# A change to a kernel

A Trainium2 kernel in raw Bass. Each change is traced through the code before it is run; then its result is given, and at the end why.

## The inputs

From the reference program:

~~~python
kernel_name = 'mk_adj_resnorm_d4_adj_r2_6266d7'
~~~

The reference program's inputs, by name, type and shape:

~~~text
x: float32 [64, 128, 256]
adj: float32 [128, 128]
L0_gnn_w3_w: float32 [256, 512]
L0_gnn_w3_b: float32 [256]
L0_gnn_u3_w: float32 [256, 256]
L0_gnn_u3_b: float32 [256]
L0_gnn_w4_w: float32 [256, 512]
L0_gnn_w4_b: float32 [256]
L0_gnn_w5_w: float32 [256, 512]
L0_gnn_w5_b: float32 [256]
L0_gnn_u5_w: float32 [256, 256]
L0_gnn_u5_b: float32 [256]
L1_gnn_Wq: float32 [256, 256]
L1_gnn_Wk: float32 [256, 256]
L1_gnn_Wv: float32 [256, 256]
L2_gnn_w_qkv: float32 [256, 768]
L2_gnn_w_proj: float32 [256, 256]
L2_gnn_b_proj: float32 [256]
L2_gnn_ln_gamma: float32 [256]
L2_gnn_ln_beta: float32 [256]
L3_gnn_W: float32 [256, 256]
L3_gnn_a: float32 [512, 1]
L3_gnn_beta: float32 [1]
~~~

## The kernel

This version passes the check below. Parts that the changes do not touch are left out, as marked.

~~~python
import concourse.bass as bass
from concourse import mybir
from contextlib import ExitStack
F32 = mybir.dt.float32
F16 = mybir.dt.float16
ALU = mybir.AluOpType
ACT = mybir.ActivationFunctionType
AX = mybir.AxisListType
B, N, D, H = 64, 128, 256, 8
P = 128
GB = 4
NG = B // GB
T = GB * N
KC = D // P
HD = D // H
HC = P // HD
ITERS = 3
EPS = 1e-5
# ... lines 19 to 23 left out
def gru_steps(more):
    out = []
    for it in range(ITERS):
        for s in GRU_STEPS:
# ... lines 28 to 37 stand in the diff
    t += [("score", 0), ("score", 1), ("score", 2), ("score", 3)]
    for b in range(GB):
# ... lines 40 to 63 stand in the diff
        self.per_group, self.step = per_group, step
        self.base = base
    def setup(self, eng):
        eng.sem_inc(self.sem, self.base)
    def at(self, g, k):
        return (g * self.per_group + k) * self.step + self.base
def build(nc, x, adj, w3_w, w3_b, u3_w, u3_b, w4_w, w4_b, w5_w, w5_b, u5_w, u5_b, Wq, Wk, Wv,
          w_qkv, w_proj, b_proj, ln_gamma, ln_beta, W3l, a3l, beta3l, out):
    ctx = ExitStack()
    with ctx:
        def sb(name, shape, dt=F32):
            return ctx.enter_context(nc.sbuf_tensor(name, shape, dt))
        def hilo(name, shape):
            return sb(name + "_hi", shape, F16), sb(name + "_lo", shape, F16)
        def sig(name, per_group, step=1, base=0):
            return Signal(ctx, nc, name, per_group, step, base)
# ... lines 80 to 82 left out
        half = sb("half", [P, 6 * GB])
        gru_bias = sb("gru_bias", [P, 3, KC])
# ... lines 85 to 89 left out
        WR, WZR, WH = hilo("WR", [P, KC, D]), hilo("WZR", [P, KC, D]), hilo("WH", [P, KC, D])
        UG, UH = hilo("UG", [P, KC, D]), hilo("UH", [P, KC, D])
# ... lines 92 to 96 left out
        hT = sb("hT", [P, KC, T])
        xT = sb("xT", [P, KC, T])
        hTs, hNs = hilo("hTs", [P, KC, T]), hilo("hNs", [P, GB, D])
# ... lines 100 to 110 stand in the diff
        u1 = sb("u1", [P, GB, D])
        junk = sb("junk", [P, N])
        norm2 = sb("norm2", [P, GB])
        q2s, k2s = hilo("q2s", [P, KC, T]), hilo("k2s", [P, KC, T])
        v2s = hilo("v2s", [P, GB, D])
        qst, kst = sb("qst", [3 * HD, H, T], F16), sb("kst", [3 * HD, H, T], F16)
        sm = sb("sm", [P, 2, HC * N])
        nmax = sb("nmax", [P, 2 * GB, HC])
        rsum = sb("rsum", [P, 2 * GB, HC])
        rinv = sb("rinv", [P, 2 * GB, HC])
# ... lines 121 to 139 stand in the diff
        def bank(name):
# ... lines 141 to 148 stand in the diff
        x_kept = sig("x_kept", 1)
        xT_ps, hT0 = sig("xT_ps", KC), sig("hT0", KC)
        hT_hi, hT_lo = sig("hT_hi", KC * ITERS), sig("hT_lo", KC * ITERS)
        hN_hi, hN_lo = sig("hN_hi", 2 * ITERS), sig("hN_lo", 2 * ITERS)
        a_ps, a_hi, a_lo = sig("a_ps", 6), sig("a_hi", 6), sig("a_lo", 6)
        r_ps, r_t, rh_f, rh_hi, rh_lo = (sig(n, 6) for n in ("r_ps", "r_t", "rh_f", "rh_hi", "rh_lo"))
# ... lines 155 to 164 stand in the diff
        q2_hi, q2_lo, k2_hi, k2_lo, v2_hi, v2_lo = (sig(n, 2) for n in
                                                    ("q2_hi", "q2_lo", "k2_hi", "k2_lo", "v2_hi", "v2_lo"))
        stacked = sig("stacked", 6 * HC, 16)
        sm_f, nmax_f, ex_f = sig("sm_f", 8), sig("nmax_f", 8), sig("ex_f", 8)
        pT_hi, pT_lo = sig("pT_hi", 8), sig("pT_lo", 8)
        rinv_f, o_f = sig("rinv_f", GB), sig("o_f", GB)
        oT_hi, oT_lo, proj_f = sig("oT_hi", 2), sig("oT_lo", 2), sig("proj_f", 2)
        base_f, baseo_f, y2_f = sig("base_f", 1), sig("baseo_f", 1), sig("y2_f", 1)
# ... lines 173 to 186 stand in the diff
        for b in range(GB):
            FREED["out1", b], FREED["head_out", b], FREED["h3", b] = (n2_f, b + 1), (o_f, b + 1), (h3_f, b + 1)
        for s in range(2 * GB):
# ... lines 190 to 200 stand in the diff
            eng.sem_inc(passed.sem, 1)
        stage = {}
        def staged(name, home, cols):
            stage[name] = home.rearrange("p a b -> p (a b)")[:, 0:KC * cols].rearrange("p (k d) -> p k d", k=KC)
# ... lines 205 to 212 stand in the diff
        wr_f, wzr_f, wh_f = o_n[:, 0:2, :], proj_o[:, 0:2, :], base2[:, 0:2, :]
        wa_f = sb("wa_f", [P, KC, 2])
        wa_t = ln_g[:, :, :]
# ... lines 216 to 220 left out
        WN = [(WQ2, qkv_home[:, :, 0:D], W_SCALE * HD ** -0.5), (WK2, qkv_home[:, :, D:2 * D], W_SCALE),
              (WV2, qkv_home[:, :, 2 * D:3 * D], W_SCALE), (WP2, stage["wp"], W_SCALE),
              ((WG[0][:, :, 0:D], WG[1][:, :, 0:D]), stage["wg"], W_SCALE),
              ((WG[0][:, :, D:D + 2], WG[1][:, :, D:D + 2]), wa_f, W_SCALE)]
        block = ctx.enter_context(nc.Block())
# ... lines 226 to 245 stand in the diff
            nc_dma += [(dst, src.rearrange("(k p) d -> p k d", p=P)) for dst, src in LOADS]
            nc_dma += [(qkv_home, w_qkv.rearrange("(k p) d -> p k d", p=P))]
# ... lines 248 to 253 left out
            with nc.allow_non_contiguous_dma("biases, one element per partition"):
# ... lines 255 to 257 left out
                for dst, src in nc_dma:
                    sp.dma_start(dst, src).then_inc(w_in.sem, 16)
            def load_x(g, first=False):
                if not first:
                    wait(sp, x_kept, g - 1, 1)
                    wait(sp, xT_ps, g - 1, KC)
                    wait(sp, hN_lo, g - 1, 2)
                sp.dma_start(x_in[:, :, :], x_of(g, x)).then_inc(x_loaded.sem, 16)
            def stack(g):
                for j in range(HC):
                    for dst, src, parts, lo_done in ((qst, q2s, (0, 0, 1), q2_lo), (kst, k2s, (0, 1, 0), k2_lo)):
                        if j == 0:
                            wait(sp, lo_done, g, 2)
                        for r, part in enumerate(parts):
# ... lines 272 to 289 stand in the diff
            pool.memset(ident[:, :], 0.0).then_inc(consts.sem, 1)
            pool.memset(half[:, :], -0.5).then_inc(consts.sem, 1)
            pool.wait_ge(consts.sem, 2)
            pool.affine_select(out=ident[:, :], in_=ident[:, :], compare_op=ALU.not_equal, fill=1.0, base=0,
                               pattern=[[-1, P]], channel_multiplier=1).then_inc(consts.sem, 1)
            pool.wait_ge(consts.sem, 3)
            def gru(step, it, g):
                k0 = KC * it
                h = xT if it == 0 else hT
                if step == "next_x":
                    for p in range(2):
                        ps = slice(2 * p, 2 * p + 2)
                        wait(pool, hN_hi, g + 1, p + 1)
                        pool.tensor_tensor(hNs[1][:, ps, :], x_in[:, ps, :], hNs[0][:, ps, :], ALU.subtract)\
                            .then_inc(hN_lo.sem, 1)
                    for c in range(KC):
                        wait(pool, hT_hi, g + 1, c + 1)
                        wait(pool, hT0, g + 1, c + 1)
                        pool.tensor_tensor(hTs[1][:, c, :], xT[:, c, :], hTs[0][:, c, :], ALU.subtract)\
                            .then_inc(hT_lo.sem, 1)
                if step == "gated":
                    for c in range(KC):
                        wait(pool, rh_hi, g, k0 + c + 1)
                        pool.tensor_tensor(rhs_[1][:, c, :], rh2[:, c, :], rhs_[0][:, c, :], ALU.subtract)\
                            .then_inc(rh_lo.sem, 1)
                if step == "candidate":
                    for c in range(KC):
                        wait(pool, c_t, g, k0 + c + 1)
                        pool.tensor_tensor(diff[:, c, :], cand[:, c, :], h[:, c, :], ALU.subtract)\
                            .then_inc(d_f.sem, 1)
                if step == "state" and it + 1 < ITERS:
                    for c in range(KC):
                        wait(pool, hT_hi, g, k0 + KC + c + 1)
                        pool.tensor_tensor(hTs[1][:, c, :], hT[:, c, :], hTs[0][:, c, :], ALU.subtract)\
# ... lines 324 to 335 stand in the diff
                                       vr[0][:, :, D:D + N], ALU.subtract).then_inc(rm_lo.sem, 1)
# ... lines 337 to 348 stand in the diff
                    wait(pool, h3_hi, g, 1)
                    pool.tensor_tensor(h3s[1][:, :, :], h3f[:, :, 0:D], h3s[0][:, :, :], ALU.subtract)\
                        .then_inc(h3_lo.sem, 1)
                    pool.tensor_scalar(bh[:, :, :], h3f[:, :, 0:D], beta_b[:, 0:1], 0.0, ALU.mult, ALU.add)\
                        .then_inc(bh_f.sem, 1)
                if step == "elu":
                    wait(pool, relu_f, g, 1)
                    pool.tensor_tensor(bh[:, :, :], bh[:, :, :], xs[2][:, :, :], ALU.add).then_inc(p3_f.sem, 1)
# ... lines 357 to 360 left out
        def _(pe):
            def mm3(dst, lhsT, rhs, first, last, again=False):
                pe.matmul(dst, lhsT[0], rhs[0], start=first, stop=False, skip_group_check=again)
                pe.matmul(dst, lhsT[0], rhs[1], start=False, stop=False, skip_group_check=again)
                return pe.matmul(dst, lhsT[1], rhs[0], start=False, stop=last, skip_group_check=again)
            def pair(t, *idx):
                return t[0][idx], t[1][idx]
            def project(dst, w, c, act, first, last, again=False):
                for k in range(KC):
                    r = mm3(dst, pair(w, slice(None), k, slice(c * P, (c + 1) * P)), pair(act, slice(None), k),
                            first and k == 0, last and k == KC - 1, again)
                return r
# ... lines 373 to 399 left out
            def gru(step, it, g):
                k0 = KC * it
# ... lines 402 to 408 stand in the diff
                        r.then_inc(xT_ps.sem, 1)
                if step == "spread":
                    if it == 0 and not (isinstance(g, int) and g == 0):
                        wait(pe, y0, g - 1, 2)
                    wait(pe, hN_lo, g, k0 + 2)
# ... lines 414 to 420 left out
                if step == "keep":
                    wait(pe, hT_lo, g, k0 + 2)
                    for c in range(KC):
                        project(SG[c][:, :], UG, c, hTs, True, False)
                if step == "reset":
                    wait(pe, a_lo, g, k0 + 2)
                    for c in range(KC):
# ... lines 428 to 434 stand in the diff
                        project(SG[c][:, :], WZR, c, aTs, False, True, again=True).then_inc(z_ps.sem, 1)
# ... lines 436 to 442 stand in the diff
                    for c in range(KC):
                        wait(pe, h_new, g, k0 + c + 1)
                        for b in range(GB):
                            r = pe.transpose(SA[b // 2][:, (b % 2) * D + c * P:(b % 2) * D + (c + 1) * P],
                                             hT[:, c, b * N:(b + 1) * N], ident[:, :])
# ... lines 448 to 459 stand in the diff
                free_bank(step, k, g)
# ... lines 461 to 467 stand in the diff
                    wait(pe, x_lo, g, 2 if step == "q1T" else 4)
                    r = project(t[:, :], dict(q1T=WQK, q2T=WQ2, k2T=WK2)[step], k, xTs, True, True)
# ... lines 470 to 508 left out
                elif step == "proj":
                    wait(pe, oT_lo, g, 2)
                    for b in range(2):
                        bb = 2 * k + b
                        for kk in range(KC):
# ... lines 514 to 522 stand in the diff
                    for b in range(GB):
                        r = pe.transpose(t[:, b * N:(b + 1) * N],
                                         h3f[:, b, D + 1:D + 2].broadcast_to([P, P]), ident[:, :])
                elif step == "attT":
                    wait(pe, eex_f, g, 1)
                    for b in range(GB):
                        r = pe.transpose(t[:, b * N:(b + 1) * N], eex[:, b * N:(b + 1) * N], ident[:, :])
                elif step == "out3":
                    wait(pe, a3_lo, g, 1)
                    wait(pe, h3_lo, g, 1)
# ... lines 533 to 539 stand in the diff
            def scaled(dst, src_, scale, done):
                act.activation(dst, src_, ACT.Copy, scale=scale).then_inc(done.sem, 1)
            for i, (dst, _, scale, cols) in enumerate(WT):
# ... lines 543 to 552 left out
            def gru(step, it, g):
                k0 = KC * it
                if step == "next_x":
                    if not (isinstance(g, int) and g == -1):
                        wait(act, a_ps, g, KC * ITERS)
# ... lines 558 to 561 left out
                    for c in range(KC):
                        wait(act, xT_ps, g + 1, c + 1)
                        act.activation(hTs[0][:, c, :], SA[c][:, :], ACT.Copy).then_inc(hT_hi.sem, 1)
                    for c in range(KC):
                        act.activation(xT[:, c, :], SA[c][:, :], ACT.Copy).then_inc(hT0.sem, 1)
# ... lines 567 to 570 left out
                if step == "spread":
                    for c in range(KC):
                        wait(act, a_ps, g, k0 + c + 1)
                        scaled(aTs[0][:, c, :], SA[c][:, :], 1 / ADJ_SCALE, a_hi)
                if step == "reset":
                    for c in range(KC):
                        wait(act, r_ps, g, k0 + c + 1)
                        act.activation(t_reset[:, c, :], SG[c][:, :], ACT.Tanh, bias=gru_bias[:, 0, c:c + 1],
                                       scale=0.5 / W_SCALE).then_inc(r_t.sem, 1)
                if step == "update":
                    for c in range(KC):
                        wait(act, z_ps, g, k0 + c + 1)
                        act.activation(t_update[:, c, :], SG[c][:, :], ACT.Tanh, bias=gru_bias[:, 1, c:c + 1],
                                       scale=0.5 / W_SCALE).then_inc(z_t.sem, 1)
# ... lines 585 to 591 stand in the diff
                        wait(act, h_new, g, k0 + c + 1)
                        act.activation(hTs[0][:, c, :], hT[:, c, :], ACT.Copy).then_inc(hT_hi.sem, 1)
                if step == "nodes" and it + 1 < ITERS:
                    for p in range(2):
                        wait(act, hN_ps, g, k0 + p + 1)
                        act.activation(hNs[0][:, 2 * p:2 * p + 2, :], SA[p][:, :].rearrange("p (b d) -> p b d", b=2),
                                       ACT.Copy).then_inc(hN_hi.sem, 1)
            def tail(step, k, g):
                if step in ("head_out", "proj", "out3"):
                    return
                if (step, k) in TILE:
                    t = tile(step, k)
# ... lines 604 to 611 stand in the diff
                    scaled(vr[0][:, pairs, 0:D], t[:, :].rearrange("p (b d) -> p b d", b=2), 1 / W_SCALE, v1_hi)
                elif step == "rel":
                    wait(act, rm_f, g, 1)
                    scaled(vr[0][:, :, D:D + N], rm[:, :].rearrange("p (b n) -> p b n", b=GB), 1.0, rm_hi)
                elif step == "out1":
                    act.activation(u1[:, k, :], t[:, 0:D], ACT.Copy).then_inc(u1_f.sem, 1)
# ... lines 618 to 623 left out
                elif step == "score":
                    wait(act, nmax_f, g, k + 1)
                    for j in range(HC):
                        r = act.activation(ex[:, k % 4, j * N:(j + 1) * N], sm[:, k % 2, j * N:(j + 1) * N], ACT.Exp,
                                           bias=nmax[:, k, j:j + 1], accum_out=rsum[:, k, j:j + 1])
# ... lines 629 to 637 left out
                elif step == "edge":
                    wait(act, h3_f, g, GB)
                    for b in range(GB):
                        r = act.activation(presum[:, b * N:(b + 1) * N], t[:, b * N:(b + 1) * N], ACT.Identity,
                                           bias=h3f[:, b, D:D + 1])
                    r.then_inc(presum_f.sem, 1)
                elif step == "edge_soft":
                    wait(act, enmax_f, g, 1)
                    for b in range(GB):
                        r = act.activation(eex[:, b * N:(b + 1) * N], edge[:, b * N:(b + 1) * N], ACT.Exp,
                                           bias=enmax[:, b:b + 1], accum_out=ersum[:, b:b + 1])
# ... lines 649 to 651 left out
                elif step == "elu":
                    wait(act, g3_f, g, GB)
                    act.activation(bh[:, :, :], g3[:, :, :], ACT.Relu).then_inc(relu_f.sem, 1)
                    wait(act, m3_f, g, 1)
                    act.activation(e3[:, :, :], m3[:, :, :], ACT.Exp).then_inc(e3_f.sem, 1)
            run_all(act, "act", gru, tail)
        @block.vector
        def _(dve):
# ... lines 660 to 666 stand in the diff
                nonlocal count
                count += 1
# ... lines 669 to 683 left out
                prepared(dve.tensor_tensor(wa_t[:, 2 * i:2 * i + 2, :], stage["wg"],
                                           a_bc[:, i:i + 1, :].broadcast_to([P, KC, D]), ALU.mult))
# ... lines 686 to 699 left out
            def gru(step, it, g):
                k0 = KC * it
                h = xT if it == 0 else hT
                if step == "spread":
                    for c in range(KC):
# ... lines 705 to 710 stand in the diff
                                                 op0=ALU.add, op1=ALU.mult).then_inc(rh_f.sem, 1)
                        wait(dve, rh_f, g, k0 + c + 1)
                        dve.tensor_copy(rhs_[0][:, c, :], rh2[:, c, :]).then_inc(rh_hi.sem, 1)
                if step == "blend":
# ... lines 715 to 724 stand in the diff
                        ps = slice(2 * p, 2 * p + 2)
                        t = SA[p][:, :].rearrange("p (b d) -> p b d", b=2)
                        if it + 1 < ITERS:
                            wait(dve, hN_hi, g, k0 + 2 + p + 1)
                            dve.tensor_tensor(hNs[1][:, ps, :], t, hNs[0][:, ps, :], ALU.subtract)\
                                .then_inc(hN_lo.sem, 1)
                        else:
# ... lines 732 to 760 stand in the diff
                    wait(dve, q1_hi, g, k + 1)
                    low(q1s[1][:, k, :], t[:, :], 1 / W_SCALE, q1s[0][:, k, :], q1_lo)
# ... lines 763 to 779 left out
                elif step == "mix1":
                    wait(dve, rn_f, g, 1)
                    for b in range(GB):
                        dve.scalar_tensor_tensor(out=y[:, b, :], in0=u1[:, b, :], scalar=rstd[:, 5, b:b + 1],
                                                 in1=xs[0][:, b, :], op0=ALU.mult, op1=ALU.add).then_inc(y1_f.sem, 1)
# ... lines 785 to 811 left out
                elif step == "head_out":
# ... lines 813 to 817 left out
                    dve.tensor_tensor(o_n[:, k, :].rearrange("p (h d) -> p h d", h=H),
                                      t[:, 0:D].rearrange("p (h d) -> p h d", h=H), ri, ALU.mult).then_inc(o_f.sem, 1)
                elif step == "oT":
# ... lines 821 to 835 stand in the diff
                elif step == "edge_soft":
                    wait(dve, presum_f, g, 1)
                    ev = edge[:, :].rearrange("p (b m) -> p b m", b=GB)
                    ab = adj_n[:, :].rearrange("p (a n) -> p a n", a=1).broadcast_to([P, GB, N])
                    dve.scalar_tensor_tensor(out=edge[:, :], in0=presum[:, :], scalar=SLOPE, in1=presum[:, :],
                                             op0=ALU.mult, op1=ALU.max).then_inc(edge_f.sem, 1)
                    wait(dve, edge_f, g, 1)
                    dve.tensor_tensor(ev, ev, ab, ALU.mult).then_inc(edge_f.sem, 1)
# ... lines 844 to 846 left out
                elif step == "attT":
                    wait(dve, eex_f, g, 1)
                    dve.reciprocal(erinv[:, :], ersum[:, :]).then_inc(erinv_f.sem, 1)
                    wait(dve, a3_hi, g, 1)
                    low(aT3[1][:, :, :], t[:, :].rearrange("p (b n) -> p b n", b=GB), 1.0, aT3[0][:, :, :], a3_lo)
                elif step == "out3":
# ... lines 853 to 855 left out
                    for b in range(2):
                        bb = 2 * k + b
                        dve.scalar_tensor_tensor(out=g3[:, bb, :], in0=t[:, b * D:(b + 1) * D],
                                                 scalar=erinv[:, bb:bb + 1], in1=bh[:, bb, :],
                                                 op0=ALU.mult, op1=ALU.add).then_inc(g3_f.sem, 1)
                elif step == "elu":
                    wait(dve, g3_f, g, GB)
# ... lines 863 to 869 stand in the diff
        'L0_gnn_w5_w', 'L0_gnn_w5_b', 'L0_gnn_u5_w', 'L0_gnn_u5_b', 'L1_gnn_Wq', 'L1_gnn_Wk', 'L1_gnn_Wv',
        'L2_gnn_w_qkv', 'L2_gnn_w_proj', 'L2_gnn_b_proj', 'L2_gnn_ln_gamma', 'L2_gnn_ln_beta',
        'L3_gnn_W', 'L3_gnn_a', 'L3_gnn_beta']
def kernel(**inputs):
# ... lines 874 to 879 left out
    for name in _INS:
        a = _np.ascontiguousarray(inputs[name])
        arrays[f"in_{name}"] = a
        args.append(nc.dram_tensor(f"in_{name}", a.shape, _mybir.dt.from_np(a.dtype), kind="ExternalInput").ap())
    args.append(nc.dram_tensor("out_x", (B, N, D), F32, kind="ExternalOutput").ap())
# ... lines 885 to 887 left out
~~~

## The check

Each version is built for the chip and then run in the instruction-level simulator with its race detector on. The run must end, and the outputs must be finite and agree with the reference within bounds. A version can fail by a data race, a semaphore race, a deadlock, NaN or inf, wrong values, a read of memory that it has not written, or a refusal by the build. The simulator fills memory that was never written with NaN and refuses most reads of bytes that still belong to an earlier tile.

## Change 1, to the kernel above

~~~diff
--- before.py
+++ after.py
@@ -28,10 +28,10 @@
             out.append(("gru", s, it))
             if s == "fresh" and it == 0:
                 out.append(("gru", "x_keep", it))
-            if s == "gated" and it == ITERS - 1 and more:
+            if s == "candidate" and it == ITERS - 1 and more:
                 out.append(("gru", "next_x", it))
     return out
-def tail_steps():
+def att_steps():
     t = [("ln", 0), ("ln_out", 0), ("x1T", 0), ("x1T", 1), ("q1T", 0), ("q1T", 1), ("v1", 0), ("v1", 1), ("rel", 0)]
     t += [("out1", b) for b in range(GB)] + [("mix1", 0), ("ln", 1), ("ln_out", 1)]
     t += [("x2T", 0), ("x2T", 1), ("q2T", 0), ("q2T", 1), ("k2T", 0), ("k2T", 1), ("v2", 0), ("v2", 1)]
@@ -40,24 +40,25 @@
         t += [("probT", 2 * b), ("probT", 2 * b + 1), ("head_out", b)]
         if b + 2 < GB:
             t += [("score", 2 * b + 4), ("score", 2 * b + 5)]
-    t += [("oT", 0), ("oT", 1), ("proj", 0), ("proj", 1), ("ln", 2), ("ln_out", 2), ("mix2", 0), ("ln", 3), ("ln_out", 3)]
-    t += [("x3T", 0), ("x3T", 1)] + [("h3", b) for b in range(GB)]
+    t += [("oT", 0), ("oT", 1), ("proj", 0), ("proj", 1)]
+    return [("att",) + s for s in t]
+def end_steps():
+    t = [("ln", 2), ("ln_out", 2), ("mix2", 0), ("ln", 3), ("ln_out", 3), ("x3T", 0), ("x3T", 1)]
+    t += [("h3", b) for b in range(GB)]
     t += [("edge", 0), ("edge_soft", 0), ("attT", 0), ("out3", 0), ("out3", 1), ("elu", 0), ("ln", 4), ("ln_out", 4)]
-    return [("tail",) + s for s in t]
+    return [("end",) + s for s in t]
 NO_TILE = ("ln", "ln_out", "mix1", "mix2", "edge_soft", "elu")
-PE_TILES = [s[1:] for s in tail_steps() if s[1] not in NO_TILE]
-GRU_N = len(gru_steps(True))
-MERGE = {e: [round(len(tail_steps()) * (i + 1) / GRU_N) for i in range(GRU_N)]
-         for e in ("pe", "act", "dve", "pool")}
-def body_order(engine, more=True):
-    tail, out, taken = tail_steps(), [], 0
-    full = gru_steps(True)
-    for s, n in zip(full, MERGE[engine]):
-        if more or s[1] != "next_x":
-            out.append(s)
-        out += tail[taken:n]
-        taken = max(taken, n)
-    return out + tail[taken:]
+ATT_TILES = [s[1:] for s in att_steps() if s[1] not in NO_TILE]
+END_TILES = [s[1:] for s in end_steps() if s[1] not in NO_TILE]
+def _default():
+    n = dict(g=len(gru_steps(True)), a=len(att_steps()), e=len(end_steps()))
+    return "".join(c for _, c in sorted([((i + 0.5) / n[c], c) for c in "age" for i in range(n[c])]))
+MERGE = {e: _default() for e in ("pe", "act", "dve", "pool")}
+def body_order(engine, streams):
+    steps = {"g": gru_steps(True), "a": att_steps(), "e": end_steps()}
+    out = [steps[c].pop(0) for c in MERGE[engine]]
+    assert not any(steps.values())
+    return [s for s in out if s[0] in streams]
 class Signal:
     def __init__(self, ctx, nc, name, per_group, step=1, base=0):
         self.sem = ctx.enter_context(nc.semaphore(name))
@@ -100,11 +101,12 @@
         aTs, rhs_ = hilo("aTs", [P, KC, T]), hilo("rhTs", [P, KC, T])
         t_reset, t_update = sb("t_reset", [P, KC, T]), sb("t_update", [P, KC, T])
         cand, rh2 = sb("cand", [P, KC, T]), sb("rh2", [P, KC, T])
-        diff, step_ = sb("diff", [P, KC, T]), sb("step", [P, KC, T])
+        diff = sb("diff", [P, KC, T])
         gru_out = rh2[:, :, :].rearrange("p c t -> p (c t)").rearrange("p (b d) -> p b d", b=GB)
         y = sb("y", [P, GB, D])
-        xs = [sb("x1", [P, GB, D]), sb("x2", [P, GB, D]), sb("x3", [P, GB, D]), sb("x4", [P, GB, D])]
-        xTs = hilo("xTs", [P, KC, T])
+        y_end = sb("y_end", [P, GB, D])
+        xs = [sb("x1", [P, GB, D]), sb("x2", [P, GB, D]), sb("x3", [P, GB, D]), y_end]
+        xTs, x3Ts = hilo("xTs", [P, KC, T]), hilo("x3Ts", [P, KC, T])
         q1s = hilo("q1s", [P, KC, T])
         vr = hilo("vr", [P, GB, D + N])
         rm = sb("rm", [P, T])
@@ -121,19 +123,20 @@
         ex = sb("ex", [P, 4, HC * N])
         pTs = hilo("pTs", [P, 2, H, N])
         o_n = sb("o_n", [P, GB, D])
-        oTs = hilo("oTs", [P, KC, T])
+        oTs = q1s
         proj_o = sb("proj_o", [P, GB, D])
         base2 = sb("base2", [P, GB, D])
-        ln_o = u1
+        ln_o = sb("ln_o", [P, GB, D])
         ln_g = sb("ln_g", [P, GB, D])
         h3f = sb("h3f", [P, GB, D + 2])
         h3s = hilo("h3s", [P, GB, D])
-        presum, edge = sm[:, 0, :], sm[:, 1, :]
+        flat_o = ln_o[:, :, :].rearrange("p b d -> p (b d)")
+        presum, edge = flat_o[:, 0:T], flat_o[:, T:2 * T]
         enmax, ersum, erinv = sb("enmax", [P, GB]), sb("ersum", [P, GB]), sb("erinv", [P, GB])
-        eex = ex[:, 0, :]
+        eex = ln_g[:, :, :].rearrange("p b d -> p (b d)")[:, 0:T]
         aT3 = hilo("aT3", [P, GB, N])
-        bh = o_n
-        g3, m3, e3 = proj_o, ln_g, u1
+        bh = base2
+        g3, m3, e3 = y_end, ln_g, ln_o
         stats = sb("stats", [P, 5, GB, 6])
         meanvar = sb("meanvar", [P, 5, GB, 2])
         vareps, rstd = sb("vareps", [P, 6, GB]), sb("rstd", [P, 6, GB])
@@ -141,8 +144,8 @@
             return ctx.enter_context(nc.psum_tensor(name, [P, 512], F32))
         SA = [bank(f"SA{i}") for i in range(2)]
         SG = [bank(f"SG{i}") for i in range(2)]
-        SC = [bank(f"SC{i}") for i in range(2)]
         ST = [bank(f"ST{i}") for i in range(2)]
+        SE = [bank(f"SE{i}") for i in range(2)]
         w_in, consts = sig("w_in", 0, 16), sig("consts", 0)
         prep, wps, whi, wlo = sig("prep", 0), sig("wps", 0), sig("whi", 0), sig("wlo", 0)
         x_loaded = sig("x_loaded", 1, 16)
@@ -155,10 +158,15 @@
         z_ps, z_t, c_ps, c_t = (sig(n, 6) for n in ("z_ps", "z_t", "c_ps", "c_t"))
         d_f, u_f, h_new, hN_ps = (sig(n, 6) for n in ("d_f", "u_f", "h_new", "hN_ps"))
         y0 = sig("y0", 2)
-        tile_ps = sig("tile_ps", len(PE_TILES))
-        ln_stats, ln_aggr, ln_ve, ln_rstd, ln_out = (sig("ln_stats", 20), sig("ln_aggr", 20), sig("ln_ve", 5),
-                                                     sig("ln_rstd", 5), sig("ln_out", 20))
-        x_hi, x_lo = sig("x_hi", 3 * KC), sig("x_lo", 3 * KC)
+        tile_ps, etile_ps = sig("tile_ps", len(ATT_TILES)), sig("etile_ps", len(END_TILES))
+        LN_NAMES = (("ln_stats", GB), ("ln_aggr", GB), ("ln_ve", 1), ("ln_rstd", 1), ("ln_out", GB))
+        ln_att = {n: sig("att_" + n, 2 * c) for n, c in LN_NAMES}
+        ln_end = {n: sig("end_" + n, 3 * c) for n, c in LN_NAMES}
+        def ln_sig(name, k):
+            s = (ln_att if k < 2 else ln_end)[name]
+            return s, (k if k < 2 else k - 2) * s.per_group // (2 if k < 2 else 3)
+        x_hi, x_lo = sig("x_hi", 2 * KC), sig("x_lo", 2 * KC)
+        x3_hi, x3_lo = sig("x3_hi", KC), sig("x3_lo", KC)
         q1_hi, q1_lo, v1_hi, v1_lo = (sig(n, 2) for n in ("q1_hi", "q1_lo", "v1_hi", "v1_lo"))
         rm_f, rm_hi, rm_lo = (sig(n, 1) for n in ("rm_f", "rm_hi", "rm_lo"))
         u1_f, n2_f, rn_f, y1_f = sig("u1_f", GB), sig("n2_f", GB), sig("rn_f", 1), sig("y1_f", GB)
@@ -173,14 +181,14 @@
         h3_f, h3_hi, h3_lo, bh_f = sig("h3_f", GB), sig("h3_hi", 1), sig("h3_lo", 1), sig("bh_f", 1)
         presum_f, edge_f, enmax_f, eex_f, erinv_f = (sig("presum_f", 1), sig("edge_f", 2), sig("enmax_f", 1),
                                                     sig("eex_f", 1), sig("erinv_f", 1))
-        a3_hi, a3_lo, g3_f, m3_f, e3_f, p3_f, y3_f = (sig("a3_hi", 1), sig("a3_lo", 1), sig("g3_f", GB, base=GB),
+        a3_hi, a3_lo, g3_f, m3_f, e3_f, p3_f, y3_f = (sig("a3_hi", 1), sig("a3_lo", 1), sig("g3_f", GB),
                                                       sig("m3_f", 1), sig("e3_f", 1), sig("p3_f", 1), sig("y3_f", 1))
         relu_f, lng_f = sig("relu_f", 1), sig("lng_f", 1)
         stored = sig("stored", 1, 16, base=16)
-        TILE = {name: i for i, name in enumerate(PE_TILES)}
+        TILE = {name: i for tiles in (ATT_TILES, END_TILES) for i, name in enumerate(tiles)}
         FREED = {}
         for c in range(2):
-            FREED["x1T", c], FREED["x2T", c], FREED["x3T", c] = (x_lo, c + 1), (x_lo, c + 3), (x_lo, c + 5)
+            FREED["x1T", c], FREED["x2T", c], FREED["x3T", c] = (x_lo, c + 1), (x_lo, c + 3), (x3_lo, c + 1)
             FREED["q1T", c], FREED["v1", c] = (q1_lo, c + 1), (v1_lo, c + 1)
             FREED["q2T", c], FREED["k2T", c], FREED["v2", c] = (q2_lo, c + 1), (k2_lo, c + 1), (v2_lo, c + 1)
             FREED["oT", c], FREED["proj", c], FREED["out3", c] = (oT_lo, c + 1), (proj_f, c + 1), (g3_f, 2 * c + 2)
@@ -190,11 +198,14 @@
             FREED["score", s], FREED["probT", s] = (sm_f, s + 1), (pT_lo, s + 1)
         FREED["rel", 0], FREED["edge", 0], FREED["attT", 0] = (rm_f, 1), (presum_f, 1), (a3_lo, 1)
         def tile(name, k):
-            return ST[TILE[name, k] % 2]
+            return (ST if (name, k) in ATT_TILES else SE)[TILE[name, k] % 2]
         def tile_full(eng, g, name, k):
-            eng.wait_ge(tile_ps.sem, tile_ps.at(g, TILE[name, k] + 1))
+            s = tile_ps if (name, k) in ATT_TILES else etile_ps
+            eng.wait_ge(s.sem, s.at(g, TILE[name, k] + 1))
         def wait(eng, s, g, k):
             eng.wait_ge(s.sem, s.at(g, k))
+        def first(g):
+            return isinstance(g, int) and g == 0
         passed = sig("passed", 0)
         def gate(eng, s, g, k):
             wait(eng, s, g, k)
@@ -205,8 +216,8 @@
             return stage[name]
         LOADS = [(staged("w3", t_reset, 2 * D), w3_w), (staged("w4", t_update, 2 * D), w4_w),
                  (staged("w5", cand, 2 * D), w5_w), (staged("u3", rh2, D), u3_w), (staged("u5", diff, D), u5_w),
-                 (staged("Wq", step_, D), Wq), (staged("Wk", xs[0], D), Wk), (staged("Wv", xs[1], D), Wv),
-                 (staged("wp", xs[3], D), w_proj), (staged("wg", y, D), W3l)]
+                 (staged("Wq", y_end, D), Wq), (staged("Wk", xs[0], D), Wk), (staged("Wv", xs[1], D), Wv),
+                 (staged("wp", h3f, D), w_proj), (staged("wg", y, D), W3l)]
         qkv_home = ex[:, :, :].rearrange("p a b -> p (a b)")[:, 0:KC * 3 * D].rearrange("p (k d) -> p k d", k=KC)
         a_bc = u1[:, 0:2, :]
         bias_in = sb("bias_in", [P, 5, KC])
@@ -226,20 +237,22 @@
         def x_of(g, src):
             return src[bass.ds(g * GB, GB)].rearrange("b n d -> n b d")
         def run_all(eng, name, gru, tail):
-            def body(g, more):
-                for kind, step, k in body_order(name, more):
-                    if kind == "gru":
-                        gru(step, k, g + 1)
-                    else:
+            def body(g, streams, more=True):
+                for kind, step, k in body_order(name, streams):
+                    if kind == "gru" and (more or step != "next_x"):
+                        gru(step, k, g + 2)
+                    if kind == "att":
+                        tail(step, k, g + 1)
+                    if kind == "end":
                         tail(step, k, g)
             gru("next_x", 0, -1)
-            for _, step, it in gru_steps(True):
-                gru(step, it, 0)
-            with eng.Fori(0, NG - 2) as g:
-                body(g, True)
-            body(NG - 2, False)
-            for _, step, k in tail_steps():
-                tail(step, k, NG - 1)
+            body(-2, ("gru",))
+            body(-1, ("gru", "att"))
+            with eng.Fori(0, NG - 3) as g:
+                body(g, ("gru", "att", "end"))
+            body(NG - 3, ("gru", "att", "end"), more=False)
+            body(NG - 2, ("att", "end"))
+            body(NG - 1, ("end",))
         @block.sync
         def _(sp):
             nc_dma = [(adj_n[:, :], adj)]
@@ -272,18 +285,21 @@
                             d = dst[HD * r:HD * (r + 1), :, :].rearrange("p (c j) t -> p c j t", j=HC)[:, :, j, :]
                             sp.dma_start(d, src[part][HD * j:HD * (j + 1), :, :]).then_inc(stacked.sem, 16)
             def store(g):
-                wait(sp, ln_out, g, 20)
+                wait(sp, ln_end["ln_out"], g, 3 * GB)
                 sp.dma_start(x_of(g, out), xs[3][:, :, :]).then_inc(stored.sem, 16)
             stored.setup(sp)
             load_x(0, first=True)
             load_x(1)
-            with sp.Fori(0, NG - 2) as g:
-                load_x(g + 2)
-                stack(g)
+            load_x(2)
+            stack(0)
+            with sp.Fori(0, NG - 3) as g:
+                load_x(g + 3)
+                stack(g + 1)
                 store(g)
-            for g in (NG - 2, NG - 1):
-                stack(g)
+            for g in (NG - 3, NG - 2):
+                stack(g + 1)
                 store(g)
+            store(NG - 1)
             wait(sp, stored, NG - 1, 1)
         @block.gpsimd
         def _(pool):
@@ -324,12 +340,16 @@
                             .then_inc(hT_lo.sem, 1)
             def tail(step, k, g):
                 if step == "ln":
-                    wait(pool, ln_ve, g, k + 1)
-                    pool.tensor_tensor(rstd[:, k, :], vareps[:, k, :], half[:, 0:GB], ALU.pow).then_inc(ln_rstd.sem, 1)
-                if step == "q2T" and k == 0:
-                    wait(pool, ln_out, g, 8)
+                    s, n = ln_sig("ln_ve", k)
+                    wait(pool, s, g, n + 1)
+                    pool.tensor_tensor(rstd[:, k, :], vareps[:, k, :], half[:, 0:GB], ALU.pow)\
+                        .then_inc(ln_sig("ln_rstd", k)[0].sem, 1)
+                if step == "ln" and k == 2:
                     lb = lnbeta_b[:, :].rearrange("p (a d) -> p a d", a=1).broadcast_to([P, GB, D])
                     pool.tensor_tensor(base2[:, :, :], xs[1][:, :, :], lb, ALU.add).then_inc(base_f.sem, 1)
+                    wait(pool, proj_f, g, 2)
+                    wait(pool, base_f, g, 1)
+                    pool.tensor_tensor(base2[:, :, :], base2[:, :, :], proj_o[:, :, :], ALU.add).then_inc(baseo_f.sem, 1)
                 if step == "rel":
                     wait(pool, rm_hi, g, 1)
                     pool.tensor_tensor(vr[1][:, :, D:D + N], rm[:, :].rearrange("p (b n) -> p b n", b=GB),
@@ -337,12 +357,8 @@
                 if step == "mix1":
                     wait(pool, n2_f, g, GB)
                     pool.tensor_tensor(rstd[:, 5, :], norm2[:, :], half[:, 0:GB], ALU.pow).then_inc(rn_f.sem, 1)
-                if step == "ln" and k == 2:
-                    wait(pool, proj_f, g, 2)
-                    wait(pool, base_f, g, 1)
-                    pool.tensor_tensor(base2[:, :, :], base2[:, :, :], proj_o[:, :, :], ALU.add).then_inc(baseo_f.sem, 1)
                 if step == "ln_out" and k == 2:
-                    wait(pool, ln_out, g, 12)
+                    wait(pool, ln_end["ln_out"], g, GB)
                     gb = gamma_b[:, :].rearrange("p (a d) -> p a d", a=1).broadcast_to([P, GB, D])
                     pool.tensor_tensor(ln_g[:, :, :], ln_o[:, :, :], gb, ALU.mult).then_inc(lng_f.sem, 1)
                 if step == "edge":
@@ -402,7 +418,7 @@
                 if step == "next_x":
                     wait(pe, x_loaded, g + 1, 1)
                     if not (isinstance(g, int) and g == -1):
-                        wait(pe, a_lo, g, KC * ITERS)
+                        wait(pe, c_t, g, KC * ITERS)
                     for c in range(KC):
                         for b in range(GB):
                             r = pe.transpose(SA[c][:, b * N:(b + 1) * N], x_in[:, b, c * P:(c + 1) * P], ident[:, :])
@@ -428,7 +444,7 @@
                         project(SG[c][:, :], WR, c, aTs, False, True).then_inc(r_ps.sem, 1)
                 if step == "fresh":
                     for c in range(KC):
-                        project(SC[c][:, :], WH, c, aTs, True, False)
+                        project(SA[c][:, :], WH, c, aTs, True, False)
                 if step == "update":
                     for c in range(KC):
                         wait(pe, r_t, g, k0 + c + 1)
@@ -436,7 +452,7 @@
                 if step == "candidate":
                     wait(pe, rh_lo, g, k0 + 2)
                     for c in range(KC):
-                        project(SC[c][:, :], UH, c, rhs_, False, True).then_inc(c_ps.sem, 1)
+                        project(SA[c][:, :], UH, c, rhs_, False, True).then_inc(c_ps.sem, 1)
                 if step == "nodes":
                     if it + 1 == ITERS and not (isinstance(g, int) and g == NG - 1):
                         wait(pe, hT0, g + 1, KC)
@@ -448,12 +464,13 @@
                             if c == KC - 1 and b % 2:
                                 r.then_inc(hN_ps.sem, 1)
             def free_bank(name, k, g):
-                i = TILE[name, k]
+                tiles, i = ATT_TILES if (name, k) in ATT_TILES else END_TILES, TILE[name, k]
                 if i >= 2:
-                    s, n = FREED[PE_TILES[i - 2]]
+                    s, n = FREED[tiles[i - 2]]
                     wait(pe, s, g, n)
-                else:
-                    wait(pe, g3_f, g - 1, GB)
+                elif not first(g):
+                    s, n = FREED[tiles[max(j for j in range(len(tiles)) if j % 2 == i)]]
+                    wait(pe, s, g - 1, n)
             def tail(step, k, g):
                 if (step, k) not in TILE:
                     return
@@ -461,7 +478,8 @@
                 t = tile(step, k)
                 if step in ("x1T", "x2T", "x3T"):
                     layer = int(step[1]) - 1
-                    wait(pe, ln_out, g, GB * (1, 2, 4)[layer])
+                    s, n = ln_sig("ln_out", (0, 1, 3)[layer])
+                    wait(pe, s, g, n + GB)
                     for b in range(GB):
                         r = pe.transpose(t[:, b * N:(b + 1) * N], xs[layer][:, b, k * P:(k + 1) * P], ident[:, :])
                 elif step in ("q1T", "q2T", "k2T"):
@@ -514,9 +532,9 @@
                             r = mm3(t[:, b * D:(b + 1) * D], pair(oTs, slice(None), kk, slice(bb * N, (bb + 1) * N)),
                                     pair(WP2, slice(None), kk), kk == 0, kk == KC - 1)
                 elif step == "h3":
-                    wait(pe, x_lo, g, 6)
+                    wait(pe, x3_lo, g, 2)
                     for kk in range(KC):
-                        r = mm3(t[:, 0:D + 2], pair(xTs, slice(None), kk, slice(k * N, (k + 1) * N)),
+                        r = mm3(t[:, 0:D + 2], pair(x3Ts, slice(None), kk, slice(k * N, (k + 1) * N)),
                                 pair(WG, slice(None), kk), kk == 0, kk == KC - 1)
                 elif step == "edge":
                     wait(pe, h3_f, g, GB)
@@ -533,7 +551,7 @@
                     for b in range(2):
                         bb = 2 * k + b
                         r = mm3(t[:, b * D:(b + 1) * D], pair(aT3, slice(None), bb), pair(h3s, slice(None), bb), True, True)
-                r.then_inc(tile_ps.sem, 1)
+                r.then_inc((tile_ps if (step, k) in ATT_TILES else etile_ps).sem, 1)
             run_all(pe, "pe", gru, tail)
         @block.scalar
         def _(act):
@@ -585,7 +603,7 @@
                 if step == "candidate":
                     for c in range(KC):
                         wait(act, c_ps, g, k0 + c + 1)
-                        act.activation(cand[:, c, :], SC[c][:, :], ACT.Tanh, bias=gru_bias[:, 2, c:c + 1],
+                        act.activation(cand[:, c, :], SA[c][:, :], ACT.Tanh, bias=gru_bias[:, 2, c:c + 1],
                                        scale=1 / W_SCALE).then_inc(c_t.sem, 1)
                 if step == "state" and it + 1 < ITERS:
                     for c in range(KC):
@@ -604,8 +622,10 @@
                     if step not in ("rel", "score"):
                         tile_full(act, g, step, k)
                 pairs = slice(2 * k, 2 * k + 2)
-                if step in ("x1T", "x2T", "x3T"):
+                if step in ("x1T", "x2T"):
                     scaled(xTs[0][:, k, :], t[:, :], 1.0, x_hi)
+                elif step == "x3T":
+                    scaled(x3Ts[0][:, k, :], t[:, :], 1.0, x3_hi)
                 elif step == "q1T":
                     scaled(q1s[0][:, k, :], t[:, :], 1 / W_SCALE, q1_hi)
                 elif step == "v1":
@@ -660,7 +680,6 @@
             def low(dst, src_, scale, hi, done):
                 dve.scalar_tensor_tensor(out=dst, in0=src_, scalar=scale, in1=hi, op0=ALU.mult, op1=ALU.subtract)\
                     .then_inc(done.sem, 1)
-            g3_f.setup(dve)
             dve.wait_ge(w_in.sem, 16 * N_LOADS)
             count = 0
             def prepared(ins):
@@ -705,6 +724,8 @@
                         wait(dve, a_hi, g, k0 + c + 1)
                         low(aTs[1][:, c, :], SA[c][:, :], 1 / ADJ_SCALE, aTs[0][:, c, :], a_lo)
                 if step == "gated":
+                    if it == 0 and not first(g):
+                        wait(dve, ln_att["ln_out"], g - 1, GB)
                     for c in range(KC):
                         wait(dve, r_t, g, k0 + c + 1)
                         dve.scalar_tensor_tensor(out=rh2[:, c, :], in0=t_reset[:, c, :], scalar=1.0, in1=h[:, c, :],
@@ -715,10 +736,10 @@
                     for c in range(KC):
                         wait(dve, d_f, g, k0 + c + 1)
                         wait(dve, z_t, g, k0 + c + 1)
-                        dve.scalar_tensor_tensor(out=step_[:, c, :], in0=t_update[:, c, :], scalar=1.0,
+                        dve.scalar_tensor_tensor(out=diff[:, c, :], in0=t_update[:, c, :], scalar=1.0,
                                                  in1=diff[:, c, :], op0=ALU.add, op1=ALU.mult).then_inc(u_f.sem, 1)
                         wait(dve, u_f, g, k0 + c + 1)
-                        dve.scalar_tensor_tensor(out=hT[:, c, :], in0=step_[:, c, :], scalar=0.5, in1=h[:, c, :],
+                        dve.scalar_tensor_tensor(out=hT[:, c, :], in0=diff[:, c, :], scalar=0.5, in1=h[:, c, :],
                                                  op0=ALU.mult, op1=ALU.add).then_inc(h_new.sem, 1)
                 if step == "nodes":
                     for p in range(2):
@@ -732,29 +753,36 @@
                             wait(dve, x_kept, g, 1)
                             wait(dve, hN_ps, g, k0 + p + 1)
                             dve.tensor_tensor(gru_out[:, ps, :], t, x_keep[:, ps, :], ALU.add).then_inc(y0.sem, 1)
-            norm_of = ((gru_out, xs[0]), (y, xs[1]), (proj_o, ln_o), (y, xs[2]), (y, xs[3]))
+            norm_of = ((gru_out, xs[0]), (y, xs[1]), (proj_o, ln_o), (y_end, xs[2]), (y_end, xs[3]))
             norm_in = ((y0, 2), (y1_f, GB), (proj_f, 2), (y2_f, 1), (y3_f, 1))
             def tail(step, k, g):
                 t = tile(step, k) if (step, k) in TILE else None
                 pairs = slice(2 * k, 2 * k + 2)
                 if step == "ln":
                     wait(dve, norm_in[k][0], g, norm_in[k][1])
-                    for b in range(GB):
-                        dve.bn_stats(out=stats[:, k, b, :], in_=norm_of[k][0][:, b, :]).then_inc(ln_stats.sem, 1)
-                    gate(dve, ln_stats, g, GB * k + GB)
-                    for b in range(GB):
-                        dve.bn_aggr(out=meanvar[:, k, b, :], in_=stats[:, k, b, :]).then_inc(ln_aggr.sem, 1)
-                    wait(dve, ln_aggr, g, GB * k + GB)
-                    dve.tensor_scalar(vareps[:, k, :], meanvar[:, k, :, 1], EPS, None, ALU.add).then_inc(ln_ve.sem, 1)
+                    st, n = ln_sig("ln_stats", k)
+                    for b in range(GB):
+                        dve.bn_stats(out=stats[:, k, b, :], in_=norm_of[k][0][:, b, :]).then_inc(st.sem, 1)
+                    gate(dve, st, g, n + GB)
+                    ag, n = ln_sig("ln_aggr", k)
+                    for b in range(GB):
+                        dve.bn_aggr(out=meanvar[:, k, b, :], in_=stats[:, k, b, :]).then_inc(ag.sem, 1)
+                    wait(dve, ag, g, n + GB)
+                    dve.tensor_scalar(vareps[:, k, :], meanvar[:, k, :, 1], EPS, None, ALU.add)\
+                        .then_inc(ln_sig("ln_ve", k)[0].sem, 1)
                 elif step == "ln_out":
-                    if k == 4:
-                        wait(dve, stored, g - 1, 1)
-                    wait(dve, ln_rstd, g, k + 1)
+                    if k == 1 and not first(g):
+                        wait(dve, base_f, g - 1, 1)
+                    s, n = ln_sig("ln_rstd", k)
+                    wait(dve, s, g, n + 1)
                     src_, dst = norm_of[k]
                     for b in range(GB):
                         dve.tensor_scalar(dst[:, b, :], src_[:, b, :], meanvar[:, k, b, 0:1], rstd[:, k, b:b + 1],
-                                          ALU.subtract, ALU.mult).then_inc(ln_out.sem, 1)
-                elif step in ("x1T", "x2T", "x3T"):
+                                          ALU.subtract, ALU.mult).then_inc(ln_sig("ln_out", k)[0].sem, 1)
+                elif step == "x3T":
+                    wait(dve, x3_hi, g, k + 1)
+                    low(x3Ts[1][:, k, :], t[:, :], 1.0, x3Ts[0][:, k, :], x3_lo)
+                elif step in ("x1T", "x2T"):
                     wait(dve, x_hi, g, 2 * (int(step[1]) - 1) + k + 1)
                     low(xTs[1][:, k, :], t[:, :], 1.0, xTs[0][:, k, :], x_lo)
                 elif step == "q1T":
@@ -821,15 +849,19 @@
                     wait(dve, oT_hi, g, k + 1)
                     low(oTs[1][:, k, :], t[:, :], 1.0, oTs[0][:, k, :], oT_lo)
                 elif step == "proj":
+                    if not first(g):
+                        wait(dve, baseo_f, g - 1, 1)
+                        wait(dve, ln_end["ln_out"], g - 1, GB)
                     tile_full(dve, g, step, k)
                     bb = bproj_b[:, :].rearrange("p (a d) -> p a d", a=1).broadcast_to([P, 2, D])
                     dve.scalar_tensor_tensor(out=proj_o[:, pairs, :], in0=t[:, :].rearrange("p (b d) -> p b d", b=2),
                                              scalar=1 / W_SCALE, in1=bb, op0=ALU.mult, op1=ALU.add)\
                         .then_inc(proj_f.sem, 1)
                 elif step == "mix2":
+                    wait(dve, stored, g - 1, 1)
                     wait(dve, lng_f, g, 1)
                     wait(dve, baseo_f, g, 1)
-                    dve.tensor_tensor(y[:, :, :], ln_g[:, :, :], base2[:, :, :], ALU.add).then_inc(y2_f.sem, 1)
+                    dve.tensor_tensor(y_end[:, :, :], ln_g[:, :, :], base2[:, :, :], ALU.add).then_inc(y2_f.sem, 1)
                 elif step == "edge":
                     wait(dve, h3_f, g, GB)
                     dve.tensor_copy(h3s[0][:, :, :], h3f[:, :, 0:D]).then_inc(h3_hi.sem, 1)
@@ -863,7 +895,7 @@
                     dve.tensor_scalar(m3[:, :, :], g3[:, :, :], 0.0, None, ALU.min).then_inc(m3_f.sem, 1)
                     wait(dve, p3_f, g, 1)
                     wait(dve, e3_f, g, 1)
-                    dve.scalar_tensor_tensor(out=y[:, :, :], in0=e3[:, :, :], scalar=-1.0, in1=bh[:, :, :],
+                    dve.scalar_tensor_tensor(out=y_end[:, :, :], in0=e3[:, :, :], scalar=-1.0, in1=bh[:, :, :],
                                              op0=ALU.add, op1=ALU.add).then_inc(y3_f.sem, 1)
             run_all(dve, "dve", gru, tail)
 _INS = ['x', 'adj', 'L0_gnn_w3_w', 'L0_gnn_w3_b', 'L0_gnn_u3_w', 'L0_gnn_u3_b', 'L0_gnn_w4_w', 'L0_gnn_w4_b',
~~~

### Trace

1. The hunks in order.
- Step lists: `next_x` moves from after the last `gated` to after the last `candidate`; the tail splits into `att_steps` and `end_steps`; `MERGE` becomes a string of letters.
- Buffers: `step_`, the own storage of `x4` and the own storage of `oTs` go; `y_end`, `x3Ts` and a separate `ln_o` come. `oTs` aliases `q1s`, `presum`/`edge`/`e3` lie in `ln_o`, `eex`/`m3` in `ln_g`, `bh` in `base2`, and `g3` and `xs[3]` in `y_end`.
- PSUM: `SC` goes, `SE` comes; fresh and candidate now use `SA`.
- Semaphores: `etile_ps`, attention and end copies of the ln signals, `x3_hi`/`x3_lo`; `g3_f` loses `base=GB` and its setup.
- `run_all`: three skewed streams. `sync`: one more load ahead.
- Engine bodies: waits renamed, with new waits at `gated`, `ln_out` 1, `proj` and `mix2`; `free_bank` rewritten.

2. Trips, with NG = 16. `body(-2)` runs gru 0, `body(-1)` runs gru 1 and att 0, and the loop g = 0..12 runs gru g+2, att g+1, end g. Then `body(13)` runs gru 15, att 14, end 13 without `next_x`, followed by att 15 with end 14, and end 15. Every stream covers 0..15. Loads are 0, 1, 2, then 3..15; stacks are 0, 1..13, 14, 15; stores are 0..12, 13, 14, 15. The counts agree.

3. Space. Removed per partition: `step_` 4 KiB, `x4` 4 KiB, `oTs` 4 KiB. Added: `y_end` 4 KiB, `x3Ts` 4 KiB, `ln_o` 4 KiB. SBUF is level. SA, SG, ST and SE are eight banks, which is all of PSUM.

4. Does fresh in `SA` overwrite a bank that DVE still reads? The aggregate is read by ACT (`a_hi`) and DVE (`a_lo`). PE's reset has `wait(pe, a_lo, g, k0 + 2)`, and fresh reads `aTs` with no wait of its own, so it relies on reset coming earlier in PE order; `GRU_STEPS` itself is left out. Between fresh and candidate the printed PE steps write `SG`, so the open accumulation group in SA is not cleared. `next_x` waits `c_t` at KC * ITERS, after ACT's last Tanh read. Nodes writes SA after `h_new`, which follows `c_t`; on the last iteration it also waits `hT0` of the next group, after ACT's reads of the transposed x. SA is ordered.

5. Is `hTs` overwritten early by `next_x` on ACT? It waits `xT_ps` of g+1, whose transposes follow the last candidate in PE order, and matmuls complete in program order. The keep reads of `hTs` are therefore done.

6. `gru_out` lies in `rh2`. Can gru g+1 overwrite it before att g normalises it? `gated` at it 0 waits `ln_att["ln_out"]`, g-1, GB. That `ln_out` is att step 1, near 1.5/48 of the body, while spread and reset precede gated, so DVE reaches its own increment first. No self-deadlock appears there.

7. Sharing between att g+1 and end g. `xs[1]` is rewritten after `wait(dve, base_f, g - 1, 1)`; Pool produces `base_f` at end `ln` 2, early in the body. `proj_o` is rewritten after `baseo_f` and the first four end `ln_out` counts of the earlier group, covering Pool's read and DVE's. Those lie early in the body and `proj` at its end, so no cycle forms. `q1s` as `oTs`: the next q1T write waits `tile_full`, from a PE instruction issued after `proj`. That alias is safe.

8. Inside end. `ln_o` is read by Pool before `lng_f`, on which mix2 waits, and `presum` is written only after `h3_f`. `eex` overwrites `ln_g` after mix2's result has been normalised. `m3` overwrites `eex` after `g3_f` reaches GB, past attT. `base2` becomes `bh` after `h3_hi`, past mix2. The final `y_end` write waits `p3_f` and `e3_f`, so ACT's Relu and the `m3` read are done. `ln_out` 4 is in place element for element, after the statistics gate. `mix2` waits `stored` g-1, with base 16: at g = 0 the value is (-1+1)*16+16 = 16, which setup supplies.

9. `ln_sig`: the end ln_out signal has 12 per group, with offsets 0, 4, 8 for k = 2, 3, 4; ve has 3, offsets 0, 1, 2. `x3T` waits `(0, 1, 3)[2]` = 3, offset 4, plus GB = 8, so after `ln_out` 3. Correct.

10. `free_bank` for the end stream. END_TILES is x3T×2, h3×4, edge, attT, out3×2: ten tiles, indices 0..9. For index 0 the last tile of the same parity is 8, (`out3`, 0), with FREED (`g3_f`, 2). For index 1 it is 9, with (`g3_f`, 4). The branch is `elif not first(g)`, and `first` is true only for a Python integer 0.

11. Which g does end meet first? `body(-2)` and `body(-1)` leave "end" out, so end 0 is trip 0 of `eng.Fori(0, NG - 3)`, where g is a loop register value. `first(g)` is then False and the wait is emitted. For x3T 0 it is `g3_f.at(g - 1, 2)` = ((g-1)*4 + 2)*1 + 0 = 4g - 2, which is -2 on trip 0. For x3T 1 it is 4g, which is 0.

12. Did the earlier code meet that? Its wait was at(-1, GB) with `base=GB`, giving 4, covered by `g3_f.setup(dve)`. Both are removed, while `stored` keeps its base for exactly this first trip. Att is different: att 0 is called with integer 0 in `body(-1)`, so its guard works. The other g-1 waits in `gated`, `ln_out` and `proj` belong to gru or att, which start at 2 and 1 in the loop. Only this one goes below zero.

13. What does PE do with a target of -2? If compared as a signed number it is met at once, and the group would be right, as nothing has used `SE` yet. If the value is held unsigned it is 4294967294 and can never be met: PE stops before x3T 0, `etile_ps` stays at 0, ACT and DVE wait in x3T, and SP waits in stack 1 for `q2_lo`. The Trainium skill does not say how a negative target is compared.

14. Weighing. The buffer moves and bank reuse close on printed waits. The one place that does not close is `wait(pe, s, g - 1, n)` on the loop's trip 0, with a target of -2 where the base was taken away. The likeliest failure is PE waiting for ever there, with a builder refusal of a negative target second; a signed comparison would let everything through. The forecast leans to a hang, with real doubt.

Verdict before the run: it deadlocks (chance of passing: 45 in 100).

### Result

The version failed with a data race.

~~~text
PsumBankConflict: PSUM bank conflict (core 0): PE WRITE(SA1) and the earlier Activation READ(SA1) both use PSUM bank 1, partitions 0-31, and nothing orders them: the earlier instruction is Activation instruction #29 and engine PE is only synchronized with Activation instructions through #28.
Prior Instruction I-4002 : ACT Activation wait:S[c_ps]>=2 out=[dt.float32@cand_set+512:[[1024, 128], [1, 512]]] in=[dt.float32@SA1_set:[[512, 128], [1, 512]], dt.float32@gru_bias_set+5:[[6, 128], [1, 1]], 0.0625, 0] func=ActivationFunctionType.Tanh  update:S[c_t]++1
Current Instruction I-731 :  PE Matmult out=[dt.float32@SA1_set:[[512, 128], [1, 128]]] in=[dt.float32@ident_set:[[128, 128], [1, 128]], dt.float32@hT_set+256:[[1024, 128], [1, 128]]] start_tensor_calc=True stop_tensor_calc=True is_transpose=True tile_size=(128, 128) tile_position=(0, 0) 
~~~

## Trying a fix

PE's instruction writes SA1 from `hT_set+256`, which is `hT[:, 0, ...]` at b = 2, in "nodes". The earlier one is Activation #29, candidate's Tanh for c = 1, giving `c_t`. At c = 0 PE waits only for `h_new` k0 + 1. That follows `d_f` 1 and `c_t` 1, so Activation is ordered only through #28. Yet b = 2 already writes `SA[b // 2]`, which is SA1. Step 4 missed this. Moving fresh and candidate from `SC` to `SA` set it off. The repair must order each Tanh read before the first transpose that writes its bank: one wait on `c_t` at k0 + KC covers every iteration and the last group. Separately, steps 11 to 13 leave a target of -2; restoring the base and setup of `g3_f` makes the first targets 2 and 4.

~~~diff
--- before.py
+++ after.py
@@ -182,5 +182,5 @@
         presum_f, edge_f, enmax_f, eex_f, erinv_f = (sig("presum_f", 1), sig("edge_f", 2), sig("enmax_f", 1),
                                                     sig("eex_f", 1), sig("erinv_f", 1))
-        a3_hi, a3_lo, g3_f, m3_f, e3_f, p3_f, y3_f = (sig("a3_hi", 1), sig("a3_lo", 1), sig("g3_f", GB),
+        a3_hi, a3_lo, g3_f, m3_f, e3_f, p3_f, y3_f = (sig("a3_hi", 1), sig("a3_lo", 1), sig("g3_f", GB, base=GB),
                                                       sig("m3_f", 1), sig("e3_f", 1), sig("p3_f", 1), sig("y3_f", 1))
         relu_f, lng_f = sig("relu_f", 1), sig("lng_f", 1)
@@ -457,4 +457,5 @@
                     if it + 1 == ITERS and not (isinstance(g, int) and g == NG - 1):
                         wait(pe, hT0, g + 1, KC)
+                    wait(pe, c_t, g, k0 + KC)
                     for c in range(KC):
                         wait(pe, h_new, g, k0 + c + 1)
@@ -681,4 +682,5 @@
                 dve.scalar_tensor_tensor(out=dst, in0=src_, scalar=scale, in1=hi, op0=ALU.mult, op1=ALU.subtract)\
                     .then_inc(done.sem, 1)
+            g3_f.setup(dve)
             dve.wait_ge(w_in.sem, 16 * N_LOADS)
             count = 0
~~~

The wait puts both candidate reads before any write of SA0 or SA1 in "nodes". ACT makes both `c_t` increments without needing "nodes" of that iteration, so no cycle forms. The base shifts every use of `g3_f` alike through `at`, and DVE's setup meets the first targets. No space changes. The first fault came in the first group, so the shared buffers of the three streams are still untested; that is the main doubt. Chance of passing: 70 in 100.

The patched version passed the check.

The run confirms that the patched version passes in the simulator; it was not run on a chip. The `c_t` wait cures the reported race. It orders a little more than the race needs: the first two transposes for c = 0 write only SA0, yet now also wait for the second Tanh. A wait just before b = 2 would spare them. The restored `g3_f` base was not tested alone, so its need is unproven.

## Why change 1 failed

The deciding rule comes from the message and from the Trainium skill's PSUM page: TensorE writing and ScalarE reading one bank and quadrant at once collide, with an error and wrong data. Before the change `SC` protected these lines, since the Tanh read other banks. A chip would be harmed whenever the two overlap or the write comes first; the path through Pool and DVE may often hide that, but nothing excludes it.

The trace in hindsight. Step 4 went wrong: "Nodes writes SA after `h_new`, which follows `c_t`" names signals without counts. Running c = 0 through b = 0..3 with the counts beside each bank would have shown it. Its `hT0` remark concerns only the last iteration; iterations 0 and 1 lack that wait, and so does the last iteration of group 15, which has no `next_x` either.

The fault forecast in steps 10 to 13 was never reached: the race sits in group 0, which `body(-2)` runs before the loop. Whether a target of -2 would hang was not run, since the patched version does not have it. Step 14 ranked wrongly, and its claim that only one place did not close was false.

To carry over. When a result is moved into PSUM banks that a later step rewrites, check for each trip of the writer's loop that the waits made by then cover the last reader of every bank that trip writes, not only the bank with the loop's index.
